# A change to a kernel

A Trainium2 kernel in Tile for eight cores. Each change is traced through the code before it is run; then its result is given, and at the end why.

## The inputs

From the reference program:

~~~python
kernel_name = 'mk_sandwich_d2_jaxref_r8_72d48a'
~~~

The reference program's inputs, by name, type and shape, before any split over the cores:

~~~text
L0_attn_x: bfloat16 [8, 512, 128]
L0_attn_ln1_w: bfloat16 [6, 128]
L0_attn_ln1_b: bfloat16 [6, 128]
L0_attn_wq: bfloat16 [6, 128, 128]
L0_attn_wk: bfloat16 [6, 128, 128]
L0_attn_wv: bfloat16 [6, 128, 128]
L0_attn_wo: bfloat16 [6, 128, 128]
L0_attn_bo: bfloat16 [6, 128]
L0_attn_ln2_w: bfloat16 [6, 128]
L0_attn_ln2_b: bfloat16 [6, 128]
L0_attn_w1: bfloat16 [6, 128, 512]
L0_attn_w2: bfloat16 [6, 512, 128]
L0_ffn_W_fc: bfloat16 [512, 128]
L0_ffn_W_proj: bfloat16 [128, 512]
L1_attn_Win: bfloat16 [128, 128]
L1_attn_bin_: bfloat16 [128]
L1_attn_A_log: bfloat16 [128, 64]
L1_attn_B: bfloat16 [128, 64]
L1_attn_C: bfloat16 [128, 64]
L1_attn_Dp: bfloat16 [128]
L1_attn_dt: bfloat16 [128]
L1_attn_Wout: bfloat16 [128, 128]
L1_attn_bout: bfloat16 [128]
L1_ffn_W_r: bfloat16 [128, 128]
L1_ffn_W_k: bfloat16 [128, 128]
L1_ffn_W_v: bfloat16 [128, 128]
L1_ffn_mu_r: bfloat16 [128]
L1_ffn_mu_k: bfloat16 [128]
~~~

## The kernel

This version passes the check below. Lines that stand in the diff are not repeated here, as marked.

~~~python
import math
import numpy as np
import ml_dtypes
import concourse.bass as bass
import concourse.tile as tile
from concourse import mybir
F = mybir.ActivationFunctionType
A = mybir.AluOpType
AX = mybir.AxisListType
BF = mybir.dt.bfloat16
F32 = mybir.dt.float32
F32R = mybir.dt.float32r
DEPTH = 6
GROUP = [list(range(8))]
SH = ("core_a", "core_b", "hbm")
def input_shard_spec():
    return {
        "L0_attn_x": (SH, None, None),
        "L1_attn_A_log": (SH, None),
        "L1_attn_B": (SH, None),
        "L1_attn_C": (SH, None),
        "L1_attn_Dp": (SH,),
        "L1_attn_dt": (SH,),
    }
def _spike_thresholds():
    def count(y):
        m, c = 0.0, 0
        for _ in range(5):
            m = 0.9 * m + y - (1.0 if m > 1.0 else 0.0)
            c += m > 1.0
        return c
    th = []
    for k in range(1, 6):
        lo, hi = 0.0, 4.0
        for _ in range(80):
            mid = 0.5 * (lo + hi)
            lo, hi = (lo, mid) if count(mid) >= k else (mid, hi)
        th.append(hi)
    return th
def _consts():
    bf = ml_dtypes.bfloat16
# ... lines 42 to 48 stand in the diff
    th = 2 * np.pi * (f + 0.25) / 512
    ang = l[:, :, None] * th[None, None, :]
    fwd = np.stack([np.cos(ang), np.sin(ang)], axis=1).reshape(128, 2 * 4 * 512).astype(bf)
    fp = (np.arange(4)[None, :] * 128 + p[:, None])
    lc = 4 * (np.arange(512) % 128) + np.arange(512) // 128
    ang2 = (2 * np.pi * (fp + 0.25) / 512)[:, :, None] * lc[None, None, :]
    inv = (np.stack([np.cos(ang2), np.sin(ang2)], axis=1) / 512).reshape(128, 2 * 4 * 512).astype(bf)
    return small, fwd, inv
def kernel(tc, ins, outs):
    nc = tc.nc
    small_np, fwd_np, inv_np = _consts()
    small_d = nc.inline_tensor(small_np, name="c_small")
# ... lines 61 to 67 stand in the diff
        tc.psum_pool(name="ps", bufs=1) as ps,
        nc.allow_low_precision(reason="bf16 branches"),
        nc.allow_non_contiguous_dma("weights"),
    ):
        V, S, G, T = nc.vector, nc.scalar, nc.gpsimd, nc.tensor
        def mm(out, lhsT, rhs, start=True, stop=True, **k):
            return T.matmul(out, lhsT, rhs, start=start, stop=stop, skip_group_check=True, **k)
        def bank(name, dt=F32, w=512):
# ... lines 76 to 235 stand in the diff
            for b in range(4):
# ... lines 237 to 334 stand in the diff
                T.transpose(p[:, k * 128:k * 128 + 128], src(k), I)
            o = cst.tile([128, n * 128], dt, name=name)
            V.tensor_copy(o[:], p[:, 0:n * 128])
            return o
        fcT = transposed(lambda k: fcw[:, k, :], 4, "fcT", F32R)
        pjT = transposed(lambda k: pjw[:, k * 128:k * 128 + 128], 4, "pjT", F32R)
        s4 = transposed(lambda k: sq5[:, (0, 2, 3, 4)[k], :], 4, "s4")
# ... lines 342 to 358 stand in the diff
        a1 = cst.tile([8, 2, 64], F32, name="a1")
        S.activation(a1[:], ssm[:, 0], F.Exp, scale=-1.0)
        dtb = dtt[:].unsqueeze(2).to_broadcast([8, 2, 64])
        ld = cst.tile([8, 2, 2, 64], F32, name="ld")
        V.tensor_tensor(ld[:, 0], a1[:], dtb, op=A.mult)
# ... lines 364 to 369 stand in the diff
        lt = cst.tile([128, 16], F32, name="lt")
        V.tensor_copy(lt[:], lt_p[:, 0:16])
# ... lines 372 to 380 stand in the diff
        for q in range(4):
            S.activation(eq4[:, q, :], lt[:, 0:8], F.Exp, scale=-float(q))
        for hh in range(2):
            sl = slice(64 * hh, 64 * hh + 64)
            for q in range(4):
                V.tensor_tensor(wq4[sl, :, hh, q], eq4[sl, q, :], lt[sl, 8:16], op=A.mult)
        kk_p = bgbank("kk_p")
        for dd in range(8):
            mm(kk_p[:, dd * 8:dd * 8 + 8], pwe[:, dd, :], wq4[:, dd].rearrange("p a b -> p (a b)"))
        kk = cst.tile([128, 4, 16], BF, name="kk")
        V.tensor_copy(kk[:].rearrange("p q (h d) -> p d h q", h=2), kk_p[:, 0:64].rearrange("p (d h q) -> p d h q", h=2, q=4))
        kf_p = bgbank("kf_p")
        for cs in range(2):
            for fb in range(4):
                sl = slice((cs * 4 + fb) * 16, (cs * 4 + fb) * 16 + 16)
                for q in range(4):
                    mm(kf_p[:, sl], fwd[:, cs, q, fb * 128:fb * 128 + 128], kk[:, q, :], start=q == 0, stop=q == 3 and cs == 1)
                if cs == 0:
                    mm(kf_p[:, sl], o1[0:1, :], dpr[:], start=False)
        kmine = cst.tile([128, 128], BF, name="kmine")
        V.tensor_copy(kmine[:], kf_p[:, 0:128])
        kall = cst.tile([128, 8, 128], BF, name="kall")
        with tc.collective(replica_groups=GROUP, shared_outs=[kall[:]], sems=1) as cc:
            (rk_,) = cc.sems
# ... lines 405 to 536 stand in the diff
~~~

## The check

Each version is built for the chip and then run in the instruction-level simulator with its race detector on. The run must end, and the outputs must be finite and agree with the reference within bounds. A version can fail by a data race, a semaphore race, a deadlock, NaN or inf, wrong values, a read of memory that it has not written, or a refusal by the build. The simulator fills memory that was never written with NaN and refuses most reads of bytes that still belong to an earlier tile. Tile gives a tile its slot at its first write; tiles of one tag take their slots in the order in which the code first writes them, while other ready work may be reordered; a deadlock over slots is found when the kernel is built.

## Change 1, to the kernel above

~~~diff
--- before.py
+++ after.py
@@ -42,7 +42,7 @@
     eye = np.eye(128, dtype=np.float32)
     cen = eye - 1.0 / 128
     blk = np.kron(np.eye(8), np.ones((16, 16))).astype(np.float32)
-    small = np.concatenate([eye, cen, blk, np.kron(np.eye(8), np.ones((16, 1)))], axis=1).astype(bf)
+    small = np.concatenate([eye, cen, blk, 0.5 * cen, np.kron(np.eye(8), np.ones((16, 1)))], axis=1).astype(bf)
     p = np.arange(128)
     f = np.arange(512)
     l = 4 * p[:, None] + np.arange(4)[None, :]
@@ -61,7 +61,7 @@
     fwd_d = nc.inline_tensor(fwd_np, name="c_fwd")
     inv_d = nc.inline_tensor(inv_np, name="c_inv")
     TH = _spike_thresholds()
-    HALVES = [(0, 256), (256, 256)]
+    H2 = range(2)
     with (
         tc.sbuf_pool(name="cst", bufs=1) as cst,
         tc.sbuf_pool(name="wrk", bufs=2) as wrk,
@@ -76,160 +76,187 @@
             return ps.tile([128, w], dt, name=name, tag="w", bufs=5)
         def bgbank(name, dt=F32, w=512):
             return ps.tile([128, w], dt, name=name, tag="bg", bufs=1)
+        def flat(ap):
+            return ap.rearrange("p a b -> p (a b)")
         S.preload_act_table_set("natural_log_exp_and_others")
+        def D(out, in_):
+            nc.sync.dma_start(out=out, in_=in_)
         x0 = cst.tile([128, 4, 128], BF, name="x0")
-        nc.sync.dma_start(out=x0[:], in_=ins["L0_attn_x"][0].rearrange("(p t) c -> p t c", t=4))
-        small = cst.tile([128, 392], BF, name="small")
-        nc.scalar.dma_start(out=small[:], in_=small_d[:, :])
-        I, C, BLK = small[:, 0:128], small[:, 128:256], small[:, 256:384]
-        rows = cst.tile([34, 128], BF, name="rows")
-        for k, n in enumerate(("ln1_w", "ln1_b", "bo", "ln2_w", "ln2_b")):
-            nc.sync.dma_start(out=rows[6 * k:6 * k + 6, :], in_=ins["L0_attn_" + n][:, :])
-        wqkv, wo2, w1 = [], [], []
-        for i in range(DEPTH):
-            a = cst.tile([128, 3, 128], BF, name=f"wqkv{i}")
-            b = cst.tile([128, 5, 128], BF, name=f"wo2_{i}")
-            c = cst.tile([128, 512], BF, name=f"w1_{i}")
-            wqkv.append(a), wo2.append(b), w1.append(c)
-        for i in range(DEPTH):
-            for j, n in enumerate(("wq", "wk", "wv")):
-                (nc.scalar if i == 0 else nc.sync).dma_start(out=wqkv[i][:, j, :], in_=ins["L0_attn_" + n][i])
-            nc.sync.dma_start(out=wo2[i][:, 0, :], in_=ins["L0_attn_wo"][i])
-            nc.sync.dma_start(out=w1[i][:], in_=ins["L0_attn_w1"][i])
-            nc.sync.dma_start(out=wo2[i][:, 1:5, :], in_=ins["L0_attn_w2"][i].rearrange("(b f) c -> f b c", b=4))
-        for k, n in enumerate(("L1_attn_bout", "L1_ffn_mu_r", "L1_ffn_mu_k")):
-            nc.gpsimd.dma_start(out=rows[30 + k:31 + k, :], in_=ins[n][:].unsqueeze(0))
-        nc.gpsimd.dma_start(out=rows[33:34, :], in_=ins["L1_attn_bin_"][:].unsqueeze(0))
+        D(x0[:], ins["L0_attn_x"][0].rearrange("(p t) c -> p t c", t=4))
+        small = cst.tile([128, 520], BF, name="small")
+        D(small[:], small_d[:, :])
+        I, C, BLK, CH, HB = small[:, 0:128], small[:, 128:256], small[:, 256:384], small[:, 384:512], small[:, 512:520]
+        rowsA = cst.tile([12, 128], BF, name="rowsA")
+        rowsB = cst.tile([23, 128], BF, name="rowsB")
+        wqkv = cst.tile([128, 6, 3, 128], BF, name="wqkv")
+        wo2 = cst.tile([128, 6, 5, 128], BF, name="wo2")
+        w1 = cst.tile([128, 6, 512], BF, name="w1")
+        L = lambda n: ins["L0_attn_" + n]
+        D(rowsA[0:6, :], L("ln1_w")[:, :])
+        for j, n in enumerate(("wq", "wk", "wv")):
+            D(wqkv[:, 0, j, :], L(n)[0])
+        D(rowsA[6:12, :], L("ln1_b")[:, :])
+        D(rowsB[0:6, :], L("ln2_w")[:, :])
+        D(rowsB[6:12, :], L("ln2_b")[:, :])
+        D(rowsB[12:18, :], L("bo")[:, :])
+        D(wo2[:, 0, 0, :], L("wo")[0])
+        D(w1[:, 0, :], L("w1")[0])
+        D(wo2[:, 0, 1:5, :], L("w2")[0].rearrange("(b f) c -> f b c", b=4))
+        for k, n in enumerate(("L1_attn_bout", "L1_ffn_mu_r", "L1_ffn_mu_k", "L1_attn_bin_")):
+            D(rowsB[18 + k:19 + k, :], ins[n][:].unsqueeze(0))
+        for j, n in enumerate(("wq", "wk", "wv")):
+            D(wqkv[:, 1:6, j, :], L(n)[1:6].rearrange("i p c -> p i c"))
+        D(wo2[:, 1:6, 0, :], L("wo")[1:6].rearrange("i p c -> p i c"))
+        D(w1[:, 1:6, :], L("w1")[1:6].rearrange("i p c -> p i c"))
+        for i in range(1, DEPTH):
+            D(wo2[:, i, 1:5, :], L("w2")[i].rearrange("(b f) c -> f b c", b=4))
         binr = cst.tile([1, 128], BF, name="binr")
-        nc.gpsimd.dma_start(out=binr[:], in_=ins["L1_attn_bin_"][:].unsqueeze(0))
+        D(binr[:], ins["L1_attn_bin_"][:].unsqueeze(0))
         dpr = cst.tile([1, 16], BF, name="dpr")
-        nc.gpsimd.dma_start(out=dpr[:], in_=ins["L1_attn_Dp"][:].unsqueeze(0))
+        D(dpr[:], ins["L1_attn_Dp"][:].unsqueeze(0))
         ssm = cst.tile([8, 3, 2, 64], BF, name="ssm")
         for k, n in enumerate(("A_log", "B", "C")):
-            nc.gpsimd.dma_start(out=ssm[:, k], in_=ins["L1_attn_" + n].rearrange("(h d) n -> d h n", h=2))
+            D(ssm[:, k], ins["L1_attn_" + n].rearrange("(h d) n -> d h n", h=2))
         dtt = cst.tile([8, 2], BF, name="dtt")
-        nc.gpsimd.dma_start(out=dtt[:], in_=ins["L1_attn_dt"][:].rearrange("(h d) -> d h", h=2))
+        D(dtt[:], ins["L1_attn_dt"][:].rearrange("(h d) -> d h", h=2))
         fcw = cst.tile([128, 4, 128], BF, name="fcw")
-        nc.gpsimd.dma_start(out=fcw[:], in_=ins["L0_ffn_W_fc"].rearrange("(b f) c -> f b c", b=4))
+        D(fcw[:], ins["L0_ffn_W_fc"].rearrange("(b f) c -> f b c", b=4))
         pjw = cst.tile([128, 512], BF, name="pjw")
-        nc.gpsimd.dma_start(out=pjw[:], in_=ins["L0_ffn_W_proj"][:, :])
+        D(pjw[:], ins["L0_ffn_W_proj"][:, :])
         sq5 = cst.tile([128, 5, 128], BF, name="sq5")
         for k, n in enumerate(("L1_attn_Win", "L1_attn_Wout", "L1_ffn_W_r", "L1_ffn_W_k", "L1_ffn_W_v")):
-            nc.gpsimd.dma_start(out=sq5[:, k], in_=ins[n][:, :])
+            D(sq5[:, k], ins[n][:, :])
         fwd = cst.tile([128, 2, 4, 512], BF, name="fwd")
-        nc.gpsimd.dma_start(out=fwd[:].rearrange("p a b c -> p (a b c)"), in_=fwd_d[:, :])
+        D(fwd[:].rearrange("p a b c -> p (a b c)"), fwd_d[:, :])
         inv = cst.tile([128, 2, 4, 512], BF, name="inv")
-        nc.gpsimd.dma_start(out=inv[:].rearrange("p a b c -> p (a b c)"), in_=inv_d[:, :])
-        eps = cst.tile([128, 1], F32, name="eps")
-        V.memset(eps[:], 1e-5)
-        eps25 = cst.tile([128, 1], F32, name="eps25")
-        V.memset(eps25[:], 25e-5)
-        oc = cst.tile([128, 1], BF, name="oc")
-        V.memset(oc[:], 1.0 / 128)
-        o1 = cst.tile([128, 128], BF, name="o1")
-        V.memset(o1[:], 1.0)
-        orow = cst.tile([1, 512], BF, name="orow")
-        V.memset(orow[:], 1.0)
-        HB = small[:, 384:392]
+        D(inv[:].rearrange("p a b c -> p (a b c)"), inv_d[:, :])
+        def const(name, v, dt=F32, w=1):
+            t = cst.tile([128, w], dt, name=name)
+            V.memset(t[:], v)
+            return t
+        eps = const("eps", 1e-5)
+        eps25 = const("eps25", 25e-5)
+        eps4 = const("eps4", 4e-5)
+        oc = const("oc", 1.0 / 128, BF)
+        o1 = const("o1", 1.0, BF, 128)
+        nth = cst.tile([128, 5], F32, name="nth")
+        for k in range(5):
+            V.memset(nth[:, k:k + 1], -float(TH[k]))
+        bs = cst.tile([128, 4, 6], F32, name="bs")
+        mv = cst.tile([128, 4, 2], F32, name="mv")
+        lv0 = cst.tile([128, 4], F32, name="lv0")
+        rs0 = cst.tile([128, 4], F32, name="rs0")
+        h0 = cst.tile([128, 4, 128], F32R, name="h0")
+        for h in H2:
+            sl = slice(2 * h, 2 * h + 2)
+            for t in (2 * h, 2 * h + 1):
+                V.bn_stats(bs[:, t, :], x0[:, t, :])
+            for t in (2 * h, 2 * h + 1):
+                V.bn_aggr(mv[:, t, :], bs[:, t, :])
+            S.activation(lv0[:, sl], mv[:, sl, 1], F.Ln, bias=eps[:, 0:1])
+            S.activation(rs0[:, sl], lv0[:, sl], F.Exp, scale=-0.5)
         Ir = cst.tile([128, 128], F32R, name="Ir")
         V.tensor_copy(Ir[:], I)
-        If = cst.tile([128, 128], F32, name="If")
-        G.tensor_copy(If[:], I)
-        vt_p = bank("vt_p", BF, 1024)
-        T.transpose(vt_p[:, 0:34], rows[:], I[0:34, 0:34])
-        vec = cst.tile([128, 34], F32, name="vec")
-        V.tensor_copy(vec[:], vt_p[:, 0:34])
-        vecb = cst.tile([128, 34], BF, name="vecb")
-        V.tensor_copy(vecb[:], vt_p[:, 0:34])
-        xt_p = bank("xt_p", BF, 1024)
         for t in range(4):
-            T.transpose(xt_p[:, t * 128:t * 128 + 128], x0[:, t, :], I)
-        x0T = cst.tile([128, 512], BF, name="x0T")
-        V.tensor_copy(x0T[:], xt_p[:, 0:512])
-        def lns(srcs, w=256, out_dt=BF, fine=False, e=eps, outs_=None):
-            nt = w // 128
-            n = len(srcs)
-            cp, sq, r, lv, rs, out = [], [], [], [], [], []
-            for h, src in enumerate(srcs):
-                c = wrk.tile([128, w], F32 if fine else BF, name="cp", tag=f"cp{h}{fine}")
-                V.tensor_copy(c[:], src)
-                cp.append(c)
-            for h in range(n):
-                q = wrk.tile([128, w], BF, name="sq", tag=f"sq{h}")
-                V.tensor_tensor(q[:], cp[h][:], cp[h][:], op=A.mult)
-                sq.append(q)
-            for h in range(n):
-                k = bank("lnr")
-                for t in range(nt):
-                    mm(k[:, w + t:w + t + 1], sq[h][:, t * 128:t * 128 + 128], oc[:])
-                r.append(k)
-            for h in range(n):
-                v = wrk.tile([128, nt], F32, name="lv", tag=f"lv{h}")
-                S.activation(v[:], r[h][:, w:w + nt], F.Ln, bias=e[:, 0:1])
-                lv.append(v)
-            for h in range(n):
-                v = wrk.tile([128, nt], F32R if fine else BF, name="rs", tag=f"rs{h}{fine}")
-                S.activation(v[:], lv[h][:], F.Exp, scale=-0.5)
-                rs.append(v)
-            for h in range(n):
-                for t in range(nt):
-                    mm(r[h][:, t * 128:t * 128 + 128], rs[h][:, t:t + 1].to_broadcast([128, 128]), Ir[:] if fine else I)
-            for h in range(n):
-                o = outs_[h] if outs_ else wrk.tile([128, w], out_dt, name="xn", tag=f"xn{h}{out_dt}")[:]
-                if len(o.shape) == 3:
-                    V.tensor_tensor(o, cp[h][:].rearrange("p (a b) -> p a b", a=nt), r[h][:, 0:w].rearrange("p (a b) -> p a b", a=nt), op=A.mult)
+            V.tensor_scalar(h0[:, t, :], x0[:, t, :], mv[:, t, 0:1], rs0[:, t:t + 1], op0=A.subtract, op1=A.mult)
+        Z = []
+        for h in H2:
+            z = ps.tile([128, 512], F32, name=f"Z{h}", tag="Z", bufs=2)
+            for t in range(2):
+                mm(z[:, t * 128:t * 128 + 128], h0[:, 2 * h + t, :], Ir[:], start=t == 0)
+            Z.append(z)
+        ZA = [z[:, 0:256] for z in Z]
+        def columns(rows, n, name):
+            p = bgbank(name + "_p", BF, 1024)
+            T.transpose(p[:, 0:n], rows[:], I[0:n, 0:n])
+            v = cst.tile([128, n], F32, name=name)
+            V.tensor_copy(v[:], p[:, 0:n])
+            b = cst.tile([128, n], BF, name=name + "b")
+            V.tensor_copy(b[:], p[:, 0:n])
+            return v, b
+        vA, vAb = columns(rowsA, 12, "vA")
+        def ln(h, src, cb=None, out=None, fine=False, e=eps):
+            cp = wrk.tile([128, 256], F32 if fine else BF, name="cp", tag=f"cp{h}{fine}")
+            sq = wrk.tile([128, 256], BF, name="sq", tag=f"sq{h}")
+            def copy():
+                if cb is None:
+                    V.tensor_copy(cp[:], src)
                 else:
-                    V.tensor_tensor(o, cp[h][:], r[h][:, 0:w], op=A.mult)
-                out.append(o)
+                    V.tensor_scalar(cp[:], src, cb, None, op0=A.add)
+            if h == 0:
+                S.activation(sq[:], src, F.Square, bias=0.0 if cb is None else cb)
+                copy()
+            else:
+                copy()
+                V.tensor_tensor(sq[:], cp[:], cp[:], op=A.mult)
+            r = bank("lnr")
+            for t in range(2):
+                mm(r[:, 256 + t:257 + t], sq[:, t * 128:t * 128 + 128], oc[:])
+            lv = wrk.tile([128, 2], F32, name="lv", tag=f"lv{h}")
+            S.activation(lv[:], r[:, 256:258], F.Ln, bias=e[:, 0:1])
+            rs = wrk.tile([128, 2], F32R if fine else BF, name="rs", tag=f"rs{h}{fine}")
+            S.activation(rs[:], lv[:], F.Exp, scale=-0.5)
+            for t in range(2):
+                mm(r[:, t * 128:t * 128 + 128], rs[:, t:t + 1].to_broadcast([128, 128]), Ir[:] if fine else I)
+            if out is None:
+                out = wrk.tile([128, 256], F32R if fine else BF, name="xn", tag=f"xn{h}{fine}")[:]
+            a, b = cp[:], r[:, 0:256]
+            if len(out.shape) == 3:
+                a, b = (v.rearrange("p (a b) -> p a b", a=2) for v in (a, b))
+            V.tensor_tensor(out, a, b, op=A.mult)
             return out
         def prep_a(i):
-            l1w, l1b = vec[:, i:i + 1], vecb[:, 6 + i:7 + i]
+            wf = cst.tile([128, 3, 128], BF, name=f"wf{i}")
             E = V if i == 0 else G
-            wf = cst.tile([128, 3, 128], BF, name=f"wf{i}")
-            E.tensor_scalar(wf[:].rearrange("p a b -> p (a b)"), wqkv[i][:].rearrange("p a b -> p (a b)"), l1w, 1.0, op0=A.mult, op1=A.mult)
-            return dict(wf=wf)
-        def prep_b(i, d):
-            l1b, bo = vecb[:, 6 + i:7 + i], vecb[:, 12 + i:13 + i]
-            l2w, l2b = vec[:, 18 + i:19 + i], vecb[:, 24 + i:25 + i]
+            E.tensor_scalar(flat(wf[:]), flat(wqkv[:, i]), vA[:, i:i + 1], 1.0, op0=A.mult, op1=A.mult)
+            pb = bgbank("pq")
+            mm(pb[:, 0:1], wqkv[:, i, 0, :], vAb[:, 6 + i:7 + i])
+            mm(pb[:, 1:2], wqkv[:, i, 2, :], vAb[:, 6 + i:7 + i])
+            bq = cst.tile([128, 2], F32, name=f"bq{i}")
+            V.tensor_copy(bq[:], pb[:, 0:2])
+            return dict(wf=wf, bq=bq)
+        def prep_b(i, d, cb):
             E = V if i == 0 else G
+            l2w, l2b, bo = vB[:, i:i + 1], vBb[:, 6 + i:7 + i], vBb[:, 12 + i:13 + i]
             woc = cst.tile([128, 5, 128], BF, name=f"woc{i}")
             smm = wrk.tile([128, 5], F32, name="smm")
             if i == 0:
                 sm = wrk.tile([128, 5], F32, name="sm")
-                V.tensor_reduce(sm[:], wo2[i][:], axis=AX.X, op=A.add)
+                V.tensor_reduce(sm[:], wo2[:, i], axis=AX.X, op=A.add)
                 V.tensor_scalar(smm[:], sm[:], 1.0 / 128, None, op0=A.mult)
+                V.tensor_tensor(woc[:], wo2[:, i], smm[:].unsqueeze(2).to_broadcast([128, 5, 128]), op=A.subtract)
             else:
                 tr = wrk.tile([128, 5, 128], F32, name="tr")
-                src, k, at = wo2[i][:], 64, 0
+                src, k, at = wo2[:, i], 64, 0
                 while k >= 1:
                     dst = tr[:, :, at:at + k]
                     G.tensor_tensor(dst, src[:, :, 0:k], src[:, :, k:2 * k], op=A.add)
                     src, at, k = dst, at + k, k // 2
                 G.tensor_scalar(smm[:].unsqueeze(2), src, 1.0 / 128, 1.0, op0=A.mult, op1=A.mult)
-            E.tensor_tensor(woc[:], wo2[i][:], smm[:].unsqueeze(2).to_broadcast([128, 5, 128]), op=A.subtract)
+                G.tensor_tensor(woc[:], wo2[:, i], smm[:].unsqueeze(2).to_broadcast([128, 5, 128]), op=A.subtract)
             w1f = cst.tile([128, 512], BF, name=f"w1f{i}")
-            E.tensor_scalar(w1f[:], w1[i][:], l2w, 0.99, op0=A.mult, op1=A.mult)
+            E.tensor_scalar(w1f[:], w1[:, i], l2w, 0.99, op0=A.mult, op1=A.mult)
             pb = bgbank("pb")
-            mm(pb[:, 0:1], wqkv[i][:, 0, :], l1b)
-            mm(pb[:, 1:2], wqkv[i][:, 2, :], l1b)
             for b in range(4):
-                mm(pb[:, 2 + b:3 + b], w1[i][:, b * 128:b * 128 + 128], l2b)
-            bc = cst.tile([128, 6], F32, name=f"bc{i}")
-            V.tensor_copy(bc[:, 0:2], pb[:, 0:2])
-            V.tensor_scalar(bc[:, 2:6], pb[:, 2:6], 0.99, None, op0=A.mult)
+                mm(pb[:, b:b + 1], w1[:, i, b * 128:b * 128 + 128], l2b)
+            b1 = cst.tile([128, 4], F32, name=f"b1{i}")
+            V.tensor_scalar(b1[:], pb[:, 0:4], 0.99, None, op0=A.mult)
             bb = wrk.tile([128, 5], BF, name="bb")
-            V.tensor_copy(bb[:], pb[:, 1:6])
-            mm(pb[:, 128:256], bb[:, 0:1].to_broadcast([128, 128]), woc[:, 0, :], stop=False)
-            mm(pb[:, 128:256], bo.to_broadcast([128, 128]), C, start=False)
+            V.tensor_copy(bb[:, 0:4], pb[:, 0:4])
+            V.tensor_copy(bb[:, 4:5], d["bq"][:, 1:2])
+            mm(pb[:, 8:9], woc[:, 0, :], bb[:, 4:5], stop=False)
+            mm(pb[:, 8:9], C, bo, start=False)
             for b in range(4):
-                mm(pb[0:1, 256:384], bb[:, 1 + b:2 + b], woc[:, 1 + b, :], start=b == 0, stop=b == 3)
-            brow = cst.tile([128, 128], BF, name=f"brow{i}")
-            V.tensor_scalar(brow[:], pb[:, 128:256], 0.125, None, op0=A.mult)
-            frow = cst.tile([1, 128], BF, name=f"frow{i}")
-            V.tensor_scalar(frow[:], pb[0:1, 256:384], 0.01, None, op0=A.mult)
+                mm(pb[:, 9:10], woc[:, 1 + b, :], bb[:, b:b + 1], start=b == 0, stop=b == 3)
+            cbs = cst.tile([128, 2], F32, name=f"cbs{i}")
+            if cb is None:
+                V.tensor_copy(cbs[:, 0:1], pb[:, 8:9])
+            else:
+                V.tensor_tensor(cbs[:, 0:1], pb[:, 8:9], cb, op=A.add)
+            V.scalar_tensor_tensor(cbs[:, 1:2], pb[:, 9:10], 0.01, cbs[:, 0:1], op0=A.mult, op1=A.add)
             pt = bgbank("pt", BF, 1024)
             for b in range(4):
-                T.transpose(pt[:, b * 128:b * 128 + 128], w1[i][:, b * 128:b * 128 + 128], I)
+                T.transpose(pt[:, b * 128:b * 128 + 128], w1[:, i, b * 128:b * 128 + 128], I)
             w1t = wrk.tile([128, 512], BF, name="w1t")
             S.activation(w1t[:], pt[:, 0:512], F.Copy)
             pl = bgbank("pl")
@@ -237,98 +264,83 @@
                 mm(pl[:, 0:128], w1t[:, b * 128:b * 128 + 128], woc[:, 1 + b, :], start=b == 0, stop=b == 3)
             lin = cst.tile([128, 128], BF, name=f"lin{i}")
             V.tensor_scalar(lin[:], pl[:, 0:128], l2w, 0.01, op0=A.mult, op1=A.mult)
-            d.update(w1f=w1f, woc=woc, bc=bc, brow=brow, frow=frow, lin=lin)
-        H2 = range(2)
+            d.update(w1f=w1f, woc=woc, b1=b1, lin=lin, ca=cbs[:, 0:1], cf=cbs[:, 1:2])
         P = [prep_a(0)]
-        xcs = []
-        for o, w in HALVES:
-            xc = bank("xc")
-            mm(xc[:, 0:w], C, x0T[:, o:o + w])
-            xcs.append(xc[:, 0:w])
-        z0 = lns(xcs, out_dt=F32R, fine=True)
-        Z = []
-        for h in H2:
-            z = ps.tile([128, 512], F32, name=f"Z{h}", tag="Z", bufs=2)
-            mm(z[:, 0:256], Ir[:], z0[h])
-            Z.append(z)
-        ZA = [z[:, 0:256] for z in Z]
-        prep_b(0, P[0])
-        P.append(prep_a(1))
+        vs = [cst.tile([128, 2, 128], BF, name=f"vs{h}") for h in H2]
+        vB = vBb = None
         for i in range(DEPTH):
             d = P[i]
-            wf, bc = d["wf"], d["bc"]
-            xn = lns(ZA)
-            kp, vp = bank("kp"), bank("vp")
-            qp = []
+            wf = d["wf"]
+            cb = P[i - 1]["cf"] if i else None
+            kq, vp, ek, eq = [], [], [], []
+            for h in H2:
+                x = ln(h, ZA[h], cb)
+                q, v = bank("kq"), bank("vp")
+                kq.append(q), vp.append(v)
+                e1 = wrk.tile([128, 256], BF, name="eq", tag=f"eq{h}")
+                e2 = wrk.tile([128, 256], BF, name="ek", tag=f"ek{h}")
+                eq.append(e1), ek.append(e2)
+                def qside():
+                    mm(q[:, 256:512], wf[:, 0, :], x, start=h == 0)
+                    return lambda: S.activation(e1[:], q[:, 256:512], F.Exp, bias=d["bq"][:, 0:1])
+                def kside():
+                    for t in range(2):
+                        mm(q[:, t * 128:t * 128 + 128], x[:, t * 128:t * 128 + 128], wf[:, 1, :], start=h == 1 and t == 0)
+                    return lambda: S.activation(e2[:], q[:, 0:256], F.Exp)
+                order = (qside, kside) if h == 0 else (kside, qside)
+                acts = [f() for f in order]
+                for a in acts:
+                    a()
+                for t in range(2):
+                    mm(v[:, t * 128:t * 128 + 128], x[:, t * 128:t * 128 + 128], wf[:, 2, :], start=t == 0)
+                V.tensor_copy(flat(vs[h][:]), v[:, 0:256])
+            if i == 0:
+                vB, vBb = columns(rowsB, 23, "vB")
+                prep_b(0, d, None)
+            cx = bank("cx")
             for h in H2:
                 for t in range(2):
-                    c = h * 256 + t * 128
-                    mm(kp[:, c:c + 128], xn[h][:, t * 128:t * 128 + 128], wf[:, 1, :])
-                for t in range(2):
-                    c = h * 256 + t * 128
-                    mm(vp[:, c:c + 128], xn[h][:, t * 128:t * 128 + 128], wf[:, 2, :])
-                q = bank("qp")
-                mm(q[:, 0:256], wf[:, 0, :], xn[h])
-                qp.append(q)
-            ek = wrk.tile([128, 512], BF, name="ek")
-            vs = wrk.tile([128, 512], BF, name="vs")
-            eq = []
-            for h in H2:
-                S.activation(ek[:, h * 256:h * 256 + 256], kp[:, h * 256:h * 256 + 256], F.Exp)
-                V.tensor_copy(vs[:, h * 256:h * 256 + 256], vp[:, h * 256:h * 256 + 256])
-                e_ = wrk.tile([128, 256], BF, name="eq", tag=f"eq{h}")
-                S.activation(e_[:], qp[h][:, 0:256], F.Exp, bias=bc[:, 0:1])
-                eq.append(e_)
-            cx = bank("cx")
-            for t in range(4):
-                mm(cx[:, 0:128], vs[:, t * 128:t * 128 + 128], ek[:, t * 128:t * 128 + 128], start=t == 0, stop=t == 3)
-            for t in range(4):
-                mm(cx[:, 128:129], ek[:, t * 128:t * 128 + 128], o1[:, 0:1], start=t == 0, stop=t == 3)
+                    mm(cx[:, 0:128], vs[h][:, t, :], ek[h][:, t * 128:t * 128 + 128], start=h == 0 and t == 0)
             for h in H2:
                 for t in range(2):
-                    mm(qp[h][:, 256 + 8 * t:264 + 8 * t], eq[h][:, t * 128:t * 128 + 128], HB)
-            rse, qn = [], []
-            for h in H2:
-                r_ = wrk.tile([128, 16], F32, name="rq", tag=f"rq{h}")
-                V.reciprocal(r_[:], qp[h][:, 256:272])
-                x_ = wrk.tile([128, 16, 16], BF, name="rse", tag=f"rse{h}")
-                G.tensor_copy(x_[:], r_[:].unsqueeze(2).to_broadcast([128, 16, 16]))
-                rse.append(x_)
+                    mm(cx[:, 128:129], ek[h][:, t * 128:t * 128 + 128], o1[:, 0:1], start=False)
             cm = wrk.tile([128, 128], BF, name="cm")
             V.tensor_tensor(cm[:], cx[:, 0:128], BLK, op=A.mult)
             rk = wrk.tile([128, 1], F32, name="rk")
             V.reciprocal(rk[:], cx[:, 128:129])
-            mm(cx[:, 256:384], cm[:], d["woc"][:, 0, :])
+            mm(cx[:, 256:384], cm[:], d["woc"][:, 0, :], start=False)
+            M = wrk.tile([128, 128], BF, name="M")
+            V.tensor_scalar(M[:], cx[:, 256:384], rk[:, 0:1], 1.0, op0=A.mult, op1=A.mult)
             for h in H2:
                 for t in range(2):
-                    mm(qp[h][:, t * 128:t * 128 + 128], rse[h][:, 8 * t:8 * t + 8, :].rearrange("p a b -> p (a b)"), I)
-            M = wrk.tile([128, 128], BF, name="M")
-            V.scalar_tensor_tensor(M[:], cx[:, 256:384], rk[:, 0:1], d["brow"][:], op0=A.mult, op1=A.add)
+                    mm(vp[h][:, 256 + 8 * t:264 + 8 * t], eq[h][:, t * 128:t * 128 + 128], HB, start=t == 0)
+                r_ = wrk.tile([128, 16], F32, name="rq", tag=f"rq{h}")
+                V.reciprocal(r_[:], vp[h][:, 256:272])
+                x_ = wrk.tile([128, 16, 16], BF, name="rse", tag=f"rse{h}")
+                V.tensor_copy(x_[:], r_[:].unsqueeze(2).to_broadcast([128, 16, 16]))
+                for t in range(2):
+                    mm(vp[h][:, t * 128:t * 128 + 128], flat(x_[:, 8 * t:8 * t + 8, :]), I, start=False)
+                n_ = wrk.tile([128, 256], BF, name="qn", tag=f"qn{h}")
+                V.tensor_tensor(n_[:], eq[h][:], vp[h][:, 0:256], op=A.mult)
+                mm(ZA[h], M[:], n_[:], start=False)
             for h in H2:
-                n_ = wrk.tile([128, 256], BF, name="qn", tag=f"qn{h}")
-                V.tensor_tensor(n_[:], eq[h][:], qp[h][:, 0:256], op=A.mult)
-                mm(ZA[h], M[:], n_[:], start=False)
-            x2 = lns(ZA)
-            for h in H2:
-                mm(ZA[h], d["lin"][:], x2[h], start=False)
-                mm(ZA[h], d["frow"][:], orow[0:1, 0:256], start=False)
-            for b in range(4):
+                x = ln(h, ZA[h], d["ca"])
                 hss = []
-                for h in H2:
+                for b in range(4):
                     hp = bank("hp")
-                    mm(hp[:, 0:256], d["w1f"][:, b * 128:b * 128 + 128], x2[h])
+                    mm(hp[:, 0:256], d["w1f"][:, b * 128:b * 128 + 128], x)
                     hs = wrk.tile([128, 256], BF, name="hs", tag=f"hs{h}", bufs=4)
-                    if b == 2 and h == 1:
-                        V.tensor_scalar(hs[:], hp[:, 0:256], bc[:, 2 + b:3 + b], 0.0, op0=A.add, op1=A.max)
+                    if (b + h) % 2:
+                        V.tensor_scalar(hs[:], hp[:, 0:256], d["b1"][:, b:b + 1], 0.0, op0=A.add, op1=A.max)
                     else:
-                        S.activation(hs[:], hp[:, 0:256], F.Relu, bias=bc[:, 2 + b:3 + b])
+                        S.activation(hs[:], hp[:, 0:256], F.Relu, bias=d["b1"][:, b:b + 1])
                     hss.append(hs)
-                for h in H2:
-                    mm(ZA[h], d["woc"][:, 1 + b, :], hss[h][:], start=False)
+                mm(ZA[h], d["lin"][:], x, start=False)
+                for b in range(4):
+                    mm(ZA[h], d["woc"][:, 1 + b, :], hss[b][:], start=False)
             if i + 1 < DEPTH:
-                prep_b(i + 1, P[i + 1])
-            if i + 2 < DEPTH:
-                P.append(prep_a(i + 2))
+                P.append(prep_a(i + 1))
+                prep_b(i + 1, P[i + 1], d["cf"])
         def transposed(src, n, name, dt=BF):
             p = bgbank(name + "_p", BF, 1024)
             for k in range(n):
@@ -342,17 +354,20 @@
         winT, wrT, wkT, wvT = (s4[:, k * 128:k * 128 + 128] for k in range(4))
         po = bgbank("po")
         mm(po[:, 0:128], sq5[:, 1, :], C)
-        mm(po[0:1, 128:256], vecb[:, 30:31], C)
+        mm(po[:, 128:129], C, vBb[:, 18:19], start=False)
+        mm(po[:, 256:384], o1[0:1, :], binr[:], start=False)
         woutT = cst.tile([128, 128], BF, name="woutT")
         V.tensor_copy(woutT[:], po[:, 0:128])
-        boutr = cst.tile([1, 128], BF, name="boutr")
-        V.tensor_copy(boutr[:], po[0:1, 128:256])
+        boutc = cst.tile([128, 1], F32, name="boutc")
+        V.tensor_copy(boutc[:], po[:, 128:129])
+        binb = cst.tile([128, 128], BF, name="binb")
+        V.tensor_copy(binb[:], po[:, 256:384])
         mixes = []
-        for k, wt in ((31, wrT), (32, wkT)):
+        for k, wt in ((19, wrT), (20, wkT)):
             a = cst.tile([128, 128], BF, name=f"mixa{k}")
-            V.tensor_scalar(a[:], wt, vec[:, k:k + 1], None, op0=A.mult)
+            V.tensor_scalar(a[:], wt, vB[:, k:k + 1], None, op0=A.mult)
             om = cst.tile([128, 1], F32, name=f"om{k}")
-            V.tensor_scalar(om[:], vec[:, k:k + 1], -1.0, 1.0, op0=A.mult, op1=A.add)
+            V.tensor_scalar(om[:], vB[:, k:k + 1], -1.0, 1.0, op0=A.mult, op1=A.add)
             b = cst.tile([128, 128], BF, name=f"mixb{k}")
             V.tensor_scalar(b[:], wt, om[:, 0:1], None, op0=A.mult)
             mixes.append((a, b))
@@ -364,6 +379,8 @@
         cb = cst.tile([8, 2, 64], F32, name="cb")
         V.tensor_tensor(cb[:], ssm[:, 1], ssm[:, 2], op=A.mult)
         V.tensor_tensor(ld[:, 1], cb[:], dtb, op=A.mult)
+        If = cst.tile([128, 128], F32, name="If")
+        G.tensor_copy(If[:], I)
         lt_p = bgbank("lt_p")
         for k in range(2):
             T.transpose(lt_p[:, 8 * k:8 * k + 8], ld[:, k].rearrange("d h n -> d (h n)"), If[0:8, 0:8])
@@ -372,9 +389,10 @@
         io = cst.tile([128, 128], F32, name="io")
         G.iota(io[:], [[4, 128]], base=0, channel_multiplier=0, allow_small_or_imprecise_dtypes=True)
         pw = cst.tile([128, 8, 128], F32, name="pw")
-        V.tensor_tensor(pw[:], lt[:, 0:8].unsqueeze(2).to_broadcast([128, 8, 128]), io[:].unsqueeze(1).to_broadcast([128, 8, 128]), op=A.mult)
+        G.tensor_tensor(pw[:], lt[:, 0:8].unsqueeze(2).to_broadcast([128, 8, 128]), io[:].unsqueeze(1).to_broadcast([128, 8, 128]), op=A.mult)
         pwe = cst.tile([128, 8, 128], F32R, name="pwe")
-        S.activation(pwe[:], pw[:], F.Exp, scale=-1.0)
+        for k in range(4):
+            S.activation(pwe[:, 2 * k:2 * k + 2], pw[:, 2 * k:2 * k + 2], F.Exp, scale=-1.0)
         wq4 = cst.tile([128, 8, 2, 4], F32R, name="wq4")
         V.tensor_scalar(wq4[:].rearrange("p a b c -> p (a b c)"), io[:, 0:64], 0.0, None, op0=A.mult)
         eq4 = cst.tile([128, 4, 8], F32, name="eq4")
@@ -405,132 +423,154 @@
             n_ = cc.remote_dma_broadcast_einops(kall[:], kmine[:], remote_sem=rk_, repeat="R p f -> S p R f")
             cc.wait_inc(rk_, n_, acquire=[kall[:]])
         kv = kall[:].rearrange("p r (s d) -> p s r d", s=8)
-        kfs = cst.tile([128, 8, 8, 16], BF, name="kfs")
-        G.tensor_copy(kfs[:], kv)
-        KR = kfs[:, 0:4].rearrange("p a b c -> p (a b c)")
-        KI = kfs[:, 4:8].rearrange("p a b c -> p (a b c)")
-        def keep(k, dt=F32R):
-            return [cst.tile([128, 256], dt, name=f"t{k}_{h}")[:] for h in H2]
-        t1 = lns(ZA, fine=True, outs_=keep(1))
-        XA = []
-        for h, (o, w) in enumerate(HALVES):
+        KRR = cst.tile([128, 4, 2, 128], BF, name="KRR")
+        KII = cst.tile([128, 4, 2, 128], BF, name="KII")
+        for cs in H2:
+            G.tensor_copy(KRR[:, :, cs, :].rearrange("p s (r d) -> p s r d", r=8), kv[:, 0:4])
+            G.tensor_copy(KII[:, :, cs, :].rearrange("p s (r d) -> p s r d", r=8), kv[:, 4:8])
+        xt_p = bgbank("xt_p", BF, 1024)
+        for t in range(4):
+            T.transpose(xt_p[:, t * 128:t * 128 + 128], x0[:, t, :], I)
+        x0T = cst.tile([128, 512], BF, name="x0T")
+        V.tensor_copy(x0T[:], xt_p[:, 0:512])
+        def keep(k, h, dt=F32R):
+            return cst.tile([128, 256], dt, name=f"t{k}_{h}")[:]
+        t1, t2, t3, XA = [], [], [], []
+        for h in H2:
+            t1.append(ln(h, ZA[h], P[5]["cf"], keep(1, h), fine=True))
             x = ps.tile([128, 512], F32, name=f"X{h}", tag="Z", bufs=2)
-            mm(x[:, 0:w], C, x0T[:, o:o + w], stop=False)
-            mm(x[:, 0:w], Ir[:], t1[h], start=False)
-            XA.append(x[:, 0:w])
-        z = lns(XA, out_dt=F32R, fine=True)
+            mm(x[:, 0:256], C, x0T[:, h * 256:h * 256 + 256], stop=False)
+            mm(x[:, 0:256], Ir[:], t1[h], start=False)
+            XA.append(x[:, 0:256])
         h2s = [[], []]
-        for b in range(4):
-            for h in H2:
+        for h in H2:
+            z = ln(h, XA[h], fine=True)
+            for b in range(4):
                 hp = bank("hp2")
-                mm(hp[:, 0:256], fcT[:, b * 128:b * 128 + 128], z[h])
+                mm(hp[:, 0:256], fcT[:, b * 128:b * 128 + 128], z)
+                h2 = wrk.tile([128, 256], F32R, name="h2", tag=f"h2{h}", bufs=4)
                 hr = wrk.tile([128, 256], F32, name="hr", tag=f"hr{h}")
                 S.activation(hr[:], hp[:, 0:256], F.Relu)
-                h2 = wrk.tile([128, 256], F32R, name="h2", tag=f"h2{h}", bufs=4)
-                if b % 2:
-                    S.activation(h2[:], hr[:], F.Square)
-                else:
-                    V.tensor_tensor(h2[:], hr[:], hr[:], op=A.mult)
+                (G if b == 1 else V).tensor_tensor(h2[:], hr[:], hr[:], op=A.mult)
                 h2s[h].append(h2)
         yp = [bank("yp") for h in H2]
-        for b in range(4):
-            for h in H2:
+        cn = [bank("cnt") for h in H2]
+        for h in H2:
+            for b in range(4):
                 mm(yp[h][:, 0:256], pjT[:, b * 128:b * 128 + 128], h2s[h][b][:], start=b == 0, stop=b == 3)
-        cn = [bank("cnt") for h in H2]
         for k in range(5):
             for h in H2:
                 sk = wrk.tile([128, 256], BF, name="sk", tag=f"sk{h}", bufs=3)
-                V.tensor_scalar(sk[:], yp[h][:, 0:256], float(TH[k]), None, op0=A.is_gt)
-                mm(cn[h][:, 0:256], C, sk[:], start=k == 0, stop=k == 4)
-        t2 = lns([c[:, 0:256] for c in cn], e=eps25, outs_=keep(2))
-        for h in H2:
+                if h == 0:
+                    V.tensor_scalar(sk[:], yp[h][:, 0:256], float(TH[k]), None, op0=A.is_gt)
+                else:
+                    S.activation(sk[:], yp[h][:, 0:256], F.Sign, bias=nth[:, k:k + 1])
+                mm(cn[h][:, 0:256], (C, CH)[h], sk[:], start=k == 0, stop=k == 4)
+        for h in H2:
+            t2.append(ln(h, cn[h][:, 0:256], None, keep(2, h), e=eps25))
             mm(XA[h], Ir[:], t2[h], start=False)
-        z = lns(XA)
         u = wrk.tile([128, 4, 128], BF, name="u")
-        up = bank("up")
-        for h in H2:
-            for t in range(2):
-                tt = 2 * h + t
-                mm(up[:, tt * 128:tt * 128 + 128], z[h][:, t * 128:t * 128 + 128], winT, stop=False)
-                mm(up[:, tt * 128:tt * 128 + 128], o1[0:1, :], binr[:], start=False)
-            S.activation(u[:, 2 * h:2 * h + 2].rearrange("p a b -> p (a b)"), up[:, h * 256:h * 256 + 256], F.Copy)
-        us = []
-        for cs in range(2):
-            p = bank("uf%d" % cs)
-            for fb in range(4):
-                for t in range(4):
-                    mm(p[:, fb * 128:fb * 128 + 128], fwd[:, cs, t, fb * 128:fb * 128 + 128], u[:, t, :], start=t == 0, stop=t == 3)
-            sb = wrk.tile([128, 512], BF, name="ufs", tag="ufs%d" % cs)
-            S.activation(sb[:], p[:], F.Copy)
-            us.append(sb)
-        pr = [wrk.tile([128, 512], BF, name=f"pr{k}") for k in range(4)]
-        V.tensor_tensor(pr[0][:], us[0][:], KR, op=A.mult)
-        V.tensor_tensor(pr[2][:], us[0][:], KI, op=A.mult)
-        V.tensor_tensor(pr[1][:], us[1][:], KI, op=A.mult)
-        yr = wrk.tile([128, 512], BF, name="yr")
-        yi = wrk.tile([128, 512], BF, name="yi")
-        V.tensor_tensor(yr[:], pr[0][:], pr[1][:], op=A.subtract)
-        V.tensor_tensor(pr[3][:], us[1][:], KR, op=A.mult)
-        V.tensor_tensor(yi[:], pr[2][:], pr[3][:], op=A.add)
+        for h in H2:
+            z = ln(h, XA[h])
+            up = bank("up")
+            for t in range(2):
+                mm(up[:, t * 128:t * 128 + 128], z[:, t * 128:t * 128 + 128], winT, start=t == 0)
+            V.tensor_tensor(u[:, 2 * h:2 * h + 2], up[:, 0:256].rearrange("p (a b) -> p a b", a=2), binb[:].unsqueeze(1).to_broadcast([128, 2, 128]), op=A.add)
         yts = [bank("yt") for h in H2]
-        for cs, y in ((0, yr), (1, yi)):
-            for h, (o, w) in enumerate(HALVES):
-                for fb in range(4):
-                    mm(yts[h][:, 0:w], y[:, fb * 128:fb * 128 + 128], inv[:, cs, fb, o:o + w], start=cs == 0 and fb == 0, stop=cs == 1 and fb == 3)
-        ops = []
+        for g in H2:
+            p = bank("uf")
+            for fb in range(2):
+                for cs in range(2):
+                    at = (2 * fb + cs) * 128
+                    for t in range(4):
+                        f0 = (2 * g + fb) * 128
+                        mm(p[:, at:at + 128], fwd[:, cs, t, f0:f0 + 128], u[:, t, :], start=t == 0 and fb == 0 and cs == 0)
+            us = wrk.tile([128, 2, 2, 128], BF, name="us")
+            S.activation(us[:].rearrange("p a b c -> p (a b c)"), p[:], F.Copy)
+            pa = wrk.tile([128, 2, 2, 128], BF, name="pa")
+            pb = wrk.tile([128, 2, 2, 128], BF, name="pb")
+            V.tensor_tensor(pa[:], us[:], KRR[:, 2 * g:2 * g + 2], op=A.mult)
+            V.tensor_tensor(pb[:], us[:], KII[:, 2 * g:2 * g + 2], op=A.mult)
+            yr = wrk.tile([128, 2, 128], BF, name="yr")
+            yi = wrk.tile([128, 2, 128], BF, name="yi")
+            V.tensor_tensor(yr[:], pa[:, :, 0], pb[:, :, 1], op=A.subtract)
+            V.tensor_tensor(yi[:], pa[:, :, 1], pb[:, :, 0], op=A.add)
+            for cs, y in ((0, yr), (1, yi)):
+                for h in H2:
+                    for fb in range(2):
+                        mm(yts[h][:, 0:256], y[:, fb, :], inv[:, cs, 2 * g + fb, h * 256:h * 256 + 256], start=g == 0 and cs == 0 and fb == 0)
         for h in H2:
             ys = wrk.tile([128, 256], BF, name="ys", tag=f"ys{h}")
             S.activation(ys[:], yts[h][:, 0:256], F.Copy)
             op_ = bank("op")
-            mm(op_[:, 0:256], woutT[:], ys[:], stop=False)
-            mm(op_[:, 0:256], boutr[:], orow[0:1, 0:256], start=False)
-            ops.append(op_[:, 0:256])
-        t3 = lns(ops, outs_=keep(3))
-        for h in H2:
+            mm(op_[:, 0:256], woutT[:], ys[:])
+            t3.append(ln(h, op_[:, 0:256], boutc[:, 0:1], keep(3, h)))
             mm(XA[h], Ir[:], t3[h], start=False)
         z3 = wrk.tile([128, 4, 130], BF, name="z3")
         V.memset(z3[:, 3, 0:2], 0.0)
-        lns(XA, outs_=[z3[:, 0:2, 2:130], z3[:, 2:4, 2:130]])
-        fin = []
-        for (a, b), name in zip(mixes, ("r", "k")):
-            p = bank("mx" + name)
-            mm(p[:, 0:256], a[:], z3[:, 0:2, 2:130], stop=False)
-            mm(p[:, 128:384], b[:], z3[:, 0:2, 2:130], start=False, stop=False)
-            mm(p[:, 256:512], a[:], z3[:, 2:4, 2:130], start=False, stop=False)
-            mm(p[:, 384:512], b[:], z3[:, 2, 2:130], start=False, stop=False)
-            mm(p[:, 0:128], b[:], z3[:, 3, 1:129], start=False)
-            fin.append(p)
-        kr = wrk.tile([128, 512], BF, name="kr")
-        S.activation(kr[:], fin[1][:], F.Relu)
-        k2 = wrk.tile([128, 512], BF, name="k2")
-        V.tensor_tensor(k2[:], kr[:], kr[:], op=A.mult)
-        rg = wrk.tile([128, 512], F32, name="rg")
-        S.activation(rg[:], fin[0][:], F.Tanh, scale=0.5)
-        rg2 = wrk.tile([128, 512], F32, name="rg2")
-        V.tensor_scalar(rg2[:], rg[:], 0.5, 0.5, op0=A.mult, op1=A.add)
-        ocs = []
-        for h, (o, w) in enumerate(HALVES):
-            vp2 = bank("vp2")
-            mm(vp2[:, 0:w], wvT, k2[:, o:o + w])
-            ov = wrk.tile([128, w], BF, name="ov", tag=f"ov{h}")
-            V.tensor_tensor(ov[:], vp2[:, 0:w], rg2[:, o:o + w], op=A.mult)
-            oc_ = bank("occ")
-            mm(oc_[:, 0:w], C, ov[:])
-            ocs.append(oc_[:, 0:w])
-        t4 = lns(ocs, outs_=keep(4))
-        mine = wrk.tile([128, 4, 128], BF, name="mine")
-        for h in H2:
-            fo = bank("fo")
-            for t in range(2):
-                tt = 2 * h + t
+        for h in H2:
+            ln(h, XA[h], None, z3[:, 2 * h:2 * h + 2, 2:130])
+        cur = lambda s: z3[:, s, 2:130]
+        prv = lambda s: z3[:, s - 1, 2:130] if s else z3[:, 3, 1:129]
+        (ra, rb), (ka, kb) = mixes
+        mine = [cst.tile([128, 256], BF, name=f"mine{h}") for h in H2]
+        bsb, rps, ovs, st = [None, None], [None, None], [None, None], [None, None]
+        for h in (1, 0):
+            fo = bgbank("fo")
+            for t in range(2):
                 dst = fo[:, t * 128:t * 128 + 128]
-                mm(dst, I, x0[:, tt, :], stop=False)
-                for k, tk in enumerate((t1, t2, t3, t4)):
-                    mm(dst, tk[h][:, t * 128:t * 128 + 128], Ir[:], start=False, stop=k == 3)
-            S.activation(mine[:, 2 * h:2 * h + 2, :].rearrange("p a b -> p (a b)"), fo[:, 0:256], F.Copy)
-        every = cst.tile([128, 8, 512], BF, name="every")
-        with tc.collective(replica_groups=GROUP, shared_outs=[every[:]], sems=1) as cc:
-            (recv,) = cc.sems
-            n_ = cc.remote_dma_broadcast_einops(every[:], mine[:].rearrange("p a b -> p (a b)"), remote_sem=recv, repeat="R p f -> S p R f")
-            cc.wait_inc(recv, n_, acquire=[every[:]])
-        nc.sync.dma_start(out=outs[0].rearrange("b (p t) c -> p b (t c)", t=4), in_=every[:])
+                mm(dst, I, x0[:, 2 * h + t, :], start=t == 0)
+                for tk in (t1, t2, t3):
+                    mm(dst, tk[h][:, t * 128:t * 128 + 128], Ir[:], start=False)
+            b_ = wrk.tile([128, 256], F32, name="bsb", tag=f"bsb{h}")
+            S.activation(b_[:], fo[:, 0:256], F.Copy)
+            bsb[h] = b_
+        for h in (1, 0):
+            rp, kp = bank("rp"), bank("kp")
+            rps[h] = rp
+            for t in range(2):
+                s_ = 2 * h + t
+                dst = kp[:, t * 128:t * 128 + 128]
+                mm(dst, ka[:], cur(s_), start=t == 0)
+                mm(dst, kb[:], prv(s_), start=False)
+            for t in range(2):
+                s_ = 2 * h + t
+                dst = rp[:, t * 128:t * 128 + 128]
+                mm(dst, cur(s_), ra[:], start=t == 0)
+                mm(dst, prv(s_), rb[:], start=False)
+            k2 = wrk.tile([128, 256], BF, name="k2", tag=f"k2{h}")
+            kr = wrk.tile([128, 256], BF, name="kr", tag=f"kr{h}")
+            S.activation(kr[:], kp[:, 0:256], F.Relu)
+            V.tensor_tensor(k2[:], kr[:], kr[:], op=A.mult)
+            rg = wrk.tile([128, 256], F32, name="rg", tag=f"rg{h}")
+            S.activation(rg[:], rp[:, 0:256], F.Tanh, scale=0.5)
+            vv = bank("vv")
+            for t in range(2):
+                mm(vv[:, t * 128:t * 128 + 128], k2[:, t * 128:t * 128 + 128], wvT, start=t == 0)
+            ov = wrk.tile([128, 2, 128], F32, name="ov", tag=f"ov{h}")
+            V.scalar_tensor_tensor(flat(ov[:]), rg[:], 1.0, vv[:, 0:256], op0=A.add, op1=A.mult)
+            ovs[h] = ov
+        S.preload_act_table_set("natural_log_exp_and_others")
+        for h in (1, 0):
+            ov = ovs[h]
+            b6 = wrk.tile([128, 2, 6], F32, name="b6", tag=f"b6{h}")
+            m2 = wrk.tile([128, 2, 2], F32, name="m2", tag=f"m2{h}")
+            for t in range(2):
+                V.bn_stats(b6[:, t, :], ov[:, t, :])
+            for t in range(2):
+                V.bn_aggr(m2[:, t, :], b6[:, t, :])
+            l_ = wrk.tile([128, 2], F32, name="l4", tag=f"l4{h}")
+            S.activation(l_[:], m2[:, :, 1], F.Ln, bias=eps4[:, 0:1])
+            r_ = wrk.tile([128, 2], F32, name="r4", tag=f"r4{h}")
+            S.activation(r_[:], l_[:], F.Exp, scale=-0.5)
+            t4 = cst.tile([128, 2, 128], F32, name=f"t4_{h}")
+            for t in range(2):
+                V.tensor_scalar(t4[:, t, :], ov[:, t, :], m2[:, t, 0:1], r_[:, t:t + 1], op0=A.subtract, op1=A.mult)
+            V.tensor_tensor(mine[h][:], flat(t4[:]), bsb[h][:], op=A.add)
+        every = [cst.tile([128, 8, 256], BF, name=f"every{h}") for h in H2]
+        with tc.collective(replica_groups=GROUP, shared_outs=[every[1][:], every[0][:]], sems=2) as cc:
+            n_ = [cc.remote_dma_broadcast_einops(every[h][:], mine[h][:], remote_sem=cc.sems[h], repeat="R p f -> S p R f") for h in (1, 0)]
+            for h in (1, 0):
+                cc.wait_inc(cc.sems[h], n_[1 - h], acquire=[every[h][:]])
+        for h in (1, 0):
+            nc.sync.dma_start(out=outs[0].rearrange("b (p t) c -> p b t c", t=4)[:, :, 2 * h:2 * h + 2, :], in_=every[h][:].rearrange("p r (t c) -> p r t c", t=2))
~~~

### Trace

1. Diff in order.
- `small` gains `0.5 * cen`: 392 to 520 columns, sliced as I, C, BLK, CH, HB.
- `HALVES` becomes `H2`.
- All loads move to the sync queue through `D`. `rows` [34,128] splits into `rowsA` [12,128] and `rowsB` [23,128]. Weights merge into `wqkv`, `wo2`, `w1`.
- The constants `nth` and `eps4` appear. The first norm uses `bn_stats`. `Z` is filled by transposing matmuls.
- `columns()` uses tag "bg" and makes `vA/vAb`, `vB/vBb`.
- `lns` becomes the per-half `ln`, with tags cp, sq, lv, rs, xn and bank "lnr". Row biases become the columns `ca` and `cf`.
- In the layer loop, `kq`, `vp` and `cx` share banks with few `start` flags.
- `po` holds three results, `pw` moves to G, and `pwe` is computed in four pieces.
- `KRR/KII` replace `kfs`, the FFN spikes use Sign on half 1, and the FFT runs in two groups.
- The tail has `fo` in "bg", `t4` by bn_stats, and two broadcasts with `sems=2`.

2. `small`: 128·4 = 512, plus 8 for `np.kron(np.eye(8), np.ones((16, 1)))`, gives 520. Slices 384:512 and 512:520 match CH and HB. Closed.

3. `rowsA`: rows 0:6 get ln1_w and rows 6:12 get ln1_b. `columns(rowsA, 12, "vA")` reads 12 rows. All of them are written.

4. `rowsB`: is each of its 23 rows written before `columns(rowsB, 23, "vB")`?
- `D(rowsB[0:6, :], L("ln2_w")...)` covers 0..5.
- `rowsB[6:12]` gets ln2_b and `rowsB[12:18]` gets bo, so 0..17 are covered.
- The loop `for k, n in enumerate(("L1_attn_bout", "L1_ffn_mu_r", "L1_ffn_mu_k", "L1_attn_bin_"))` writes `rowsB[18 + k:19 + k, :]`. At k=0 this is row 18, at k=1 row 19, and at k=3 (last) row 21.
- No printed line writes row 22. There are four names, not five.
- The old count closes exactly: 5·6 + 3 + 1 = 34 rows, numbered 0..33. The new count is 18 + 4 = 22, while the tile and the call say 23.

5. Is row 22 read? `T.transpose(p[:, 0:n], rows[:], I[0:n, 0:n])` takes `rows[:]`, all 23 partitions, with n = 23. Partition 22 of `rowsB` is an operand over its 128 columns. `V.tensor_copy(v[:], p[:, 0:n])` and the `b` copy then read column 22 as well. The tile comes from `cst`, with no memset. The later uses touch `vB` columns up to 20 (`vB[:, k:k + 1]` with k = 19, 20) and `vBb[:, 18:19]`, so column 22 feeds no result if the transpose only moves data. That does not undo the read itself: 256 bytes of partition 22 go into TensorE without ever being written. By the Trainium skill's TensorE page, a PE transpose is a matmul with the data as one operand and the identity as the other, so the row is read. The call sits under `if i == 0`, so it runs on every schedule. This is a failure.

6. The remaining places, starting with shared banks. `kq` for h=0: `qside` goes first with `start=h == 0`, clearing the bank's bits; `kside` with start False finds clear bits and overwrites columns 0:256. For h=1, `kside` t=0 starts and `qside` follows with False. This agrees with the skill's PSUM page on `first_mm`, which clears bits and not data.

7. `vp`: after `V.tensor_copy(flat(vs[h][:]), v[:, 0:256])`, the HB matmul with `start=t == 0` clears the bank, so the `start=False` matmuls into 0:256 overwrite the old v. `cx`: one start at h=0, t=0; columns 128 and 256:384 find clear bits. `po` follows the same pattern. `pb` uses start=True on columns 0..3, one matmul each, then 8 and 9 in separate sequential groups. All close.

8. Bank slots: 5 (w) + 1 (bg) + 2 (Z) = 8. One layer's first writes in `w` begin lnr, kq, vp, lnr, kq, vp, cx. The sixth can take the slot of the first lnr, freed by the `xn` multiply; the seventh can take that of half 1's lnr, freed by its own `xn` multiply. Neither waits on a later tile. `X0` takes a Z slot after `ln(0, ZA[0], ...)`, the last reader of Z0. In "bg", each tile's readers precede the next tile's first write. No cycle.

9. Biases: `ca` is the prior `cf` plus column 8, and `cf` is `ca` plus 0.01·column 9. `ln(h, ZA[h], cb)` takes the previous layer's `cf`, and the middle norm takes `ca`. For half 1, Sign sums to 2·count − 5; CH halves it and centering removes the constant. Consistent.

10. FFT: `at = (2 * fb + cs) * 128` matches `us` as [fb, cs, c]. `yr` and `yi` keep the old signs. `cur`/`prv` use `z3[:, 3, 1:129]` for s = 0, with columns 0:2 of slice 3 zeroed. Closed.

11. The final collective: `n_` is built for h in (1, 0), so `n_[1 - h]` is 0 for h=1 and 1 for h=0, each with its own `cc.sems[h]`. No semaphore is shared between the transfers. Closed. G operands (`KRR`, `pw`, `hr`) are all in SBUF.

12. Weighing: the other places close on their lines. Row 22 of `rowsB` is read by the transpose with no writer, regardless of schedule and early in layer 0. The forecast is a failure there as a read of never-written memory; since that memory holds NaN, a report as NaN is the nearest alternative.

Verdict before the run: it reads memory that it has not written, or goes out of bounds (chance of passing: 6 in 100).

### Result

The version produced NaN or inf.

~~~text
concourse.bass_interp.WorkerFailure: Worker process crashed during simulation: 1 (exit code 1), 2 (exit code 1), 3 (exit code 1), 4 (exit code 1), 5 (exit code 1), 6 (exit code 1), 7 (exit code 1), 8 (exit code 1)
Worker 1 raised bass_rust.NonfiniteError: vB_p_276 has 128 nan elements, 4.3478260869565215%
(The other workers' errors are in this exception's `raised`, and on stderr.)
~~~

## Trying a fix

Steps 4 and 5 found this: row 22 of `rowsB` has no writer. The message's 128 NaN elements in `vB_p` are column 22 over 128 partitions, and 128 / (128 · 23) is the printed 4.3478260869565215%. The tile and the call must both say 22.

~~~diff
--- before.py
+++ after.py
@@ -88,5 +88,5 @@
         I, C, BLK, CH, HB = small[:, 0:128], small[:, 128:256], small[:, 256:384], small[:, 384:512], small[:, 512:520]
         rowsA = cst.tile([12, 128], BF, name="rowsA")
-        rowsB = cst.tile([23, 128], BF, name="rowsB")
+        rowsB = cst.tile([22, 128], BF, name="rowsB")
         wqkv = cst.tile([128, 6, 3, 128], BF, name="wqkv")
         wo2 = cst.tile([128, 6, 5, 128], BF, name="wo2")
@@ -296,5 +296,5 @@
                 V.tensor_copy(flat(vs[h][:]), v[:, 0:256])
             if i == 0:
-                vB, vBb = columns(rowsB, 23, "vB")
+                vB, vBb = columns(rowsB, 22, "vB")
                 prep_b(0, d, None)
             cx = bank("cx")
~~~

The loads write 18 + 4 = 22 rows, so the transpose now reads only written rows. The highest column used later is 20, inside the 22, and no slot count changes. The run stopped in layer 0, so a second fault in the long rewritten tail could still have been hidden, either in values or in ordering. The other counts close in the trace, which makes a pass likely. Chance of passing: 85 in 100.

The patched version passed the check.

The pass confirms that row 22 was the fault: the patched version has 22 rows loaded, transposed and copied. It does not show that the rest is right on a chip, where the patched version was not run. The patch cures the fault and gives up nothing of the change. Its two hunks were run only together. The other `columns` call, with 12 rows loaded of 12, needs no mending.

## Why change 1 failed

The rule that decides the case, NaN in memory that was never written, comes from the check's text. Before the change every row had a loader: five names of six rows, three single rows and `rows[33:34, :]` filled the 34-row tile exactly.

On a chip (not run), row 22 would hold whatever bytes were there before; if the transpose only moves data there too, they would fill only an unused column.

The trace in hindsight. Steps 4 and 5 decided it and hold: 22 rows written, 23 read, on every schedule.

Step 12 is off in one point. It put the failure first as "a read of never-written memory", while the run reported NaN, which the same step gave as "the nearest alternative".

The result settles the doubt in step 5, "if the transpose only moves data": one NaN column of 23 shows that it does in the simulator. The patched version's pass bears out the closures of steps 6 to 11 in the simulator.

To carry over. When separate row loads are repacked into one tile, count the rows that the loads write and compare them with the tile's height and with every whole-tile read of it, such as a transpose.
